# A change to a kernel

A Trainium2 kernel in raw Bass. Each change is traced through the code before it is run; then its result is given, and at the end why.

## The inputs

From the reference program:

~~~python
kernel_name = 'mk_seq_preln_d2_jaxref_r8_fc35a2'
~~~

The reference program's inputs, by name, type and shape:

~~~text
L0_attn_x: float32 [16, 256, 256]
L0_attn_wq: float32 [256, 256]
L0_attn_wk: float32 [256, 256]
L0_attn_wv: float32 [256, 256]
L0_attn_wo: float32 [256, 256]
L0_ffn_w_gate_up: float32 [2048, 256]
L0_ffn_w_down: float32 [256, 1024]
L1_attn_Wq: float32 [256, 256]
L1_attn_bq: float32 [256]
L1_attn_Wk: float32 [256, 64]
L1_attn_bk: float32 [64]
L1_attn_Wv: float32 [256, 64]
L1_attn_bv: float32 [64]
L1_attn_Wo: float32 [64, 256]
L1_attn_bo: float32 [256]
L1_ffn_Wg: float32 [8, 256]
L1_ffn_W1: float32 [8, 176, 256]
L1_ffn_W2: float32 [8, 176, 256]
L1_ffn_W3: float32 [8, 256, 176]
~~~

## The kernel

This version passes the check below. Parts that the changes do not touch are left out, as marked.

~~~python
from contextlib import ExitStack
import numpy as np
import concourse.bass as bass
from concourse import mybir
F32 = mybir.dt.float32
F32R = mybir.dt.float32r
BF16 = mybir.dt.bfloat16
I32 = mybir.dt.int32
U32 = mybir.dt.uint32
ALU = mybir.AluOpType
ACT = mybir.ActivationFunctionType
AX = mybir.AxisListType
P = 128
NSEQ, T, E = 16, 256, 256
# ... lines 15 to 26 left out
WB_CHUNK = (2 * INTER0 * NC + INTER0 // P * E) // NSEQ
UP1 = NC * 2 * HID
REST = HID - P
WD_MAIN = NEXP * (UP1 + E)
NTAIL = 9
FF_BLOCK = 2 * NC * P + E
NMAIN = WD_MAIN // FF_BLOCK
WT_CHUNK = -(-NEXP * E // NTAIL)
WMAX = max(WB_CHUNK * NSEQ, WD_MAIN)
GROUPS = ((0, 10), (10, NSEQ))
# ... lines 37 to 49 left out
TOKENS = token_groups()
NTILES = sum(g.tiles for g in TOKENS)
# ... lines 52 to 57 left out
def live(seq):
    return not isinstance(seq, int) or 0 <= seq < NSEQ
# ... lines 60 to 86 left out
def build(nc, x_in, wqkv0, wo0, w_ff0, wq1, wkv1, bq1, bkv1, wo1, bo1, w_moe, w_tail, w_gate,
          c_cos0, c_sin0, c_ident, c_mask, c_tri, c_base, c_count, c_pick, out):
    ctx = ExitStack()
    with ctx:
        def sb(name, shape, dt=F32):
            return ctx.enter_context(nc.sbuf_tensor(name, shape, dt))
        x = sb("x_res", [P, NSEQ * NT, E])
# ... lines 94 to 151 left out
        def wqkv_at(w, layer, c, c0, n):
            base = c * W0 if layer == 0 else c * E
            return w[:, base + c0:base + c0 + n]
        def wo_at(w, layer, c):
            base = NC * W0 + c * E if layer == 0 else NC * E
            return w[0:P if layer == 0 else 64, base:base + E]
# ... lines 158 to 162 left out
        def routing(R):
# ... lines 164 to 180 left out
            def v_ln(dve, s):
                dve.wait_ge(R.residual, s + 1)
                if live(s - 1):
                    dve.wait_ge(S.mv, s * 2)
                plain(dve)
                for j in range(NT):
                    nc.vector.bn_stats(R.st[:, j, :], x[:, cols(2 * s + j, 1), :].rearrange("p a e -> p (a e)"))\
                        .then_inc(S.st, 1)
                dve.wait_ge(S.st, s * 2 + 2)
                if live(s - 1):
                    dve.wait_ge(S.rs, s * 4)
                plain(dve)
                for j in range(NT):
                    nc.vector.bn_aggr(R.mv[:, j, :], R.st[:, j, :]).then_inc(S.mv, 1)
# ... lines 195 to 280 left out
            def v_index(dve, s, p):
# ... lines 282 to 285 left out
                first = [g for g, (a, _) in enumerate(GROUPS) if isinstance(s, int) and s == a]
                last = [g for g, (_, b) in enumerate(GROUPS) if isinstance(s, int) and s == b - 1]
# ... lines 288 to 325 left out
            def v_weights(dve, s):
                dve.wait_ge(S.tanh, s + 1)
                nc.vector.tensor_scalar(R.weights[:, cols(s * 4, NT)], R.th, 0.5, 0.5, ALU.mult, ALU.add)
                nc.vector.tensor_scalar(R.weights[:, cols(s * 4 + NT, NT)], R.th, -0.5, 0.5, ALU.mult, ALU.add)\
                    .then_inc(S.weights, 1)
# ... lines 331 to 348 left out
            out.S, out.v_ln, out.p_ln, out.act_xn, out.pe_xT, out.act_hi, out.v_lo = S, v_ln, p_ln, act_xn, pe_xT, act_hi, v_lo
            out.pe_scores, out.v_rank, out.pe_pos, out.v_index = pe_scores, v_rank, pe_pos, v_index
            out.act_tanh, out.v_weights, out.p_scatter = act_tanh, v_weights, p_scatter
            return out
        def experts(R, route, layer):
# ... lines 354 to 356 left out
            S.table = ctx.enter_context(nc.semaphore("e_table"))
# ... lines 358 to 369 left out
            S.stored = [ctx.enter_context(nc.semaphore(f"e_stored{k}")) for k in range(3)]
            S.gathered = [ctx.enter_context(nc.semaphore(f"e_gathered{k}")) for k in range(2)]
            S.added = ctx.enter_context(nc.semaphore("e_added"))
            S.out = ctx.enter_context(nc.semaphore("e_out"))
            G2 = 2 * HID
            items = [(s, c, j) for s in range(NSEQ) for c in range(2) for j in range(NT)]
            end_item = [4 * g.seqs[1] for g in TOKENS]
            def uses(n, k, depth):
                return len(range(k, n, depth))
# ... lines 379 to 385 stand in the diff
                o = [S.count, COUNT[g, part]]
                def linked(instruction):
                    instruction.then_inc(S.count, 1)
                    o[1] += 1
                    dve.wait_ge(S.count, o[1])
                one = slice(0, P)
                if part == 0:
                    linked(nc.vector.tensor_tensor(R.load, R.ends[one, g, :], R.base[one, g, :], ALU.subtract))
                    linked(nc.vector.tensor_scalar(R.load, R.load, 1.0 / P, None, ALU.mult))
# ... lines 395 to 406 left out
                if part == 1:
# ... lines 408 to 422 left out
                    table = R.table[0:1, :, grp.tile:grp.tile + tiles]
                    linked(nc.vector.tensor_copy(table[:, 2, :], R.local[0:1, 0:tiles]))
                    linked(nc.vector.tensor_scalar(R.expert[:, 0:tiles], R.expert[:, 0:tiles], float(NEXP - 1), None, ALU.min))
                    linked(nc.vector.tensor_scalar(R.local[:, 0:tiles], R.expert[:, 0:tiles], float(UP1), None, ALU.mult))
                    linked(nc.vector.tensor_copy(table[:, 0, :], R.local[0:1, 0:tiles]))
                    linked(nc.vector.tensor_scalar(R.local[:, 0:tiles], R.expert[:, 0:tiles], float(E), None, ALU.mult))
                    nc.vector.tensor_copy(table[:, 1, :], R.local[0:1, 0:tiles]).then_inc(S.table, 1)
# ... lines 430 to 438 left out
                    linked(nc.vector.tensor_tensor(jump[:, 1:], R.until[:, 1:], R.until[:, :NEXP - 1], ALU.subtract))
                    linked(nc.vector.tensor_tensor(
                        big, R.rows[:, mine].rearrange("p (i o) -> p i o", o=1).to_broadcast([P, items, NEXP]),
                        R.base[:, g, :].rearrange("p (o e) -> p o e", o=1).to_broadcast([P, items, NEXP]), ALU.is_ge))
                    linked(nc.vector.tensor_tensor(
                        big, big, jump.rearrange("p (o e) -> p o e", o=1).to_broadcast([P, items, NEXP]), ALU.mult))
                    linked(nc.vector.tensor_reduce(R.shift[:, 0:items], big, axis=AX.X, op=ALU.add))
                    nc.vector.tensor_tensor(R.index[:, mine], R.rows[:, mine], R.shift[:, 0:items], ALU.subtract)\
                        .then_inc(S.index, 1)
# ... lines 448 to 454 stand in the diff
                            if i == grp.tile:
                                eng.wait_ge(S.table, g + 1)
                                for p in range(2):
                                    eng.wait_ge(route.S.scattered[p], 64 * ((grp.seqs[1] + 1 - p) // 2))
                                eng.wait_ge(route.S.filled, NEXP * 16 * (g + 1))
                        if i == 0:
                            eng.wait_ge(layer["S"].up, NSEQ * INTER0 // P)
                        row = eng.value_load(R.table[0:1, 2, i:i + 1], min_val=0, max_val=SORTED - P)
                        if i >= 4:
# ... lines 464 to 470 left out
                        eng.dma_start(y_sorted[g][first:first + P, :], R.y[:, n % 3, :]).then_inc(S.stored[n % 3], 16)
                dst = out.rearrange("b (j p) e -> p (b j) e", p=P)
                for s in range(NSEQ):
                    eng.wait_ge(S.added, 4 * s + 4)
                    eng.dma_start(dst[:, 2 * s:2 * s + 2, :], x[:, 2 * s:2 * s + 2, :]).then_inc(S.out, 16)
                eng.wait_ge(S.out, 16 * NSEQ)
            XT, DOWN = 0, 2
            def up_bank(i):
                return 1 if i < NARROW or i % 2 == 0 else 3
# ... lines 480 to 487 stand in the diff
                    if k >= 3 and k - 3 < NARROW:
                        eng.wait_ge(S.hT_lo, k - 2)
# ... lines 490 to 495 stand in the diff
                def up(k):
                    eng.wait_ge(S.xT_lo, k + 1)
                    if k >= 1:
                        eng.wait_ge(S.h, k if k <= NARROW else k - 1)
                    o = ps[up_bank(k)][:, 0:G2]
                    for c in range(NC):
                        hi, lo = (t[:, k % 2, c * P:(c + 1) * P] for t in (R.xT_hi, R.xT_lo))
                        wh, wl = (w[:, bass.ds(at[k][0] + c * G2, G2)] for w in (wff_hi, wff_lo))
                        eng.matmul(o, hi, wh, start=(c == 0), stop=False)
                        eng.matmul(o, hi, wl, start=False, stop=False)
                        mm = eng.matmul(o, lo, wh, start=False, stop=(c == NC - 1))
                    mm.then_inc(S.up, 1)
                def hT(k):
                    eng.wait_ge(S.h, k + 1)
                    if k < NARROW:
                        eng.wait_ge(S.xT_lo, min(k + 3, NTILES))
                    elif k >= 1:
                        eng.wait_ge(S.hT_lo, k)
                    for c in range(2):
                        mm = eng.transpose(ps[hT_bank(k)][:, c * P:(c + 1) * P], R.h[:, k % 2, c * P:(c + 1) * P],
                                           ident[:, :])
                    mm.then_inc(S.hT_ps, 1)
                def down(k):
                    eng.wait_ge(S.hT_lo, k + 1)
                    if k >= 1:
                        eng.wait_ge(S.y, k)
                    o = ps[DOWN][:, 0:E]
                    hi, lo = (t[:, k % 2, :] for t in (R.hT_hi, R.hT_lo))
                    wh, wl = (w[:, bass.ds(at[k][1] + NEXP * UP1, E)] for w in (wff_hi, wff_lo))
                    wt = wtail[:, bass.ds(at[k][1], E)]
                    eng.matmul(o, hi[:, 0:P], wh, start=True, stop=False)
                    eng.matmul(o, hi[:, 0:P], wl, start=False, stop=False)
                    eng.matmul(o, lo[:, 0:P], wh, start=False, stop=False)
                    eng.matmul(o, hi[:, P:2 * P], wt, start=False, stop=False)
                    eng.matmul(o, lo[0:REST, P:2 * P], wtail[0:REST, bass.ds(at[k][1], E)], start=False, stop=True)\
                        .then_inc(S.down, 1)
                if i == 0:
                    eng.wait_ge(layer["S"].h, NSEQ * INTER0 // P)
# ... lines 534 to 541 stand in the diff
                    up(i)
                if i + 1 < NTILES:
                    for g, grp in enumerate(TOKENS):
                        if i + 1 == grp.tile:
                            eng.wait_ge(S.table, g + 1)
                    offsets(i + 1)
                if 1 <= i <= NTILES:
# ... lines 549 to 562 stand in the diff
                        eng.wait_ge(S.h, k - 1)
                    nc.scalar.activation(R.sg[:, k % 2, :], ps[up_bank(k)][:, 0:HID], ACT.Silu).then_inc(S.silu, 1)
                def hT(k):
                    eng.wait_ge(S.hT_ps, k + 1)
                    if k >= 2:
                        eng.wait_ge(S.down, k - 1)
                    nc.scalar.copy(R.hT_hi[:, k % 2, :], ps[hT_bank(k)][:, 0:E]).then_inc(S.hT_hi, 1)
                def y(k):
                    eng.wait_ge(S.down, k + 1)
                    if k >= 3:
# ... lines 573 to 588 stand in the diff
                done[0] += 1
                s, c, j = items[n]
                eng.wait_ge(S.gathered[s % 2], 64 * (s // 2 + 1))
                if c:
                    eng.wait_ge(S.added, n - 1)
                xs = x[:, 2 * s + j, :]
# ... lines 595 to 605 stand in the diff
                        eng.wait_ge(S.count, CLEARED)
                    else:
                        eng.wait_ge(S.hT_ps, k - 1)
                    u = ps[up_bank(k)]
                    nc.vector.tensor_tensor(R.h[:, k % 2, 0:HID], u[:, HID:G2], R.sg[:, k % 2, :], ALU.mult)
                    nc.vector.tensor_tensor(R.h[:, k % 2, P + 64:P + 64 + REST], u[:, HID + P:G2], R.sg[:, k % 2, P:HID],
                                            ALU.mult).then_inc(S.h, 1)
                def hT(k):
                    eng.wait_ge(S.hT_hi, k + 1)
                    nc.vector.tensor_tensor(R.hT_lo[:, k % 2, :], ps[hT_bank(k)][:, 0:E],
                                            R.hT_hi[:, k % 2, :].bitcast(F32), ALU.subtract).then_inc(S.hT_lo, 1)
# ... lines 617 to 630 stand in the diff
                    for _ in range(2):
                        if done[0] < end_item[0]:
                            add(eng)
            def sums(eng):
                while done[0] < len(items):
                    add(eng)
            def pool(eng):
                first = 0
                for g, grp in enumerate(TOKENS):
                    eng.wait_ge(S.index, g + 1)
                    last = grp.tile + grp.tiles
                    for k in range(3):
                        eng.wait_ge(S.stored[k], 16 * uses(last, k, 3))
                    for n in range(first, end_item[g]):
                        s, c, j = items[n]
                        w = 4 * s + NT * c + j
                        if n >= 8:
                            eng.wait_ge(S.added, n - 7)
                        nc.gpsimd.indirect_dma_start(
                            out=R.ring[:, n % 8, :], out_offset=None, in_=y_sorted[g],
# ... lines 651 to 657 stand in the diff
            R = region
            S = Names()
            S.ln_st = ctx.enter_context(nc.semaphore(f"a_ln_st"))
            S.ln_mv = ctx.enter_context(nc.semaphore(f"a_ln_mv"))
            S.ln_rs = ctx.enter_context(nc.semaphore(f"a_ln_rs"))
            S.xn = ctx.enter_context(nc.semaphore(f"a_xn"))
            S.xT_ps = ctx.enter_context(nc.semaphore(f"a_xT_ps"))
            S.xT_hi = ctx.enter_context(nc.semaphore(f"a_xT_hi"))
            S.xT_lo = ctx.enter_context(nc.semaphore(f"a_xT_lo"))
# ... lines 667 to 725 left out
            def pe_rows_begin(pe, s, p, u):
# ... lines 727 to 730 left out
                if not (isinstance(s, int) and U * s + u < 2):
# ... lines 732 to 758 left out
            def pe_main_begin(pe, s, p, u):
                if u == 0:
                    pe.wait_ge(S.max_in, (s + 1) * A.MAXIMA * 16)
                if not (isinstance(s, int) and U * s + u < 2):
# ... lines 763 to 786 left out
            def pe_av(pe, s, p, g):
# ... lines 788 to 791 left out
                if g % 2 == 0 and not (isinstance(s, int) and A.OE * s + g // 2 < 1):
# ... lines 793 to 828 left out
            def pe_step0(pe, t, p):
# ... lines 830 to 881 left out
                def xT():
                    if live(t + 3):
                        if live(t + 2):
                            pe.wait_ge(S.qkT_lo, (t + 2) * 2 + 1)
                        pe_xT(pe, t + 3, 5)
# ... lines 887 to 900 left out
                units(3, [xT, oT, av_1_and_maxima])
# ... lines 902 to 932 left out
            def act_exp(act, s, p, u):
# ... lines 934 to 936 left out
                if u % 3 == 0 and not (isinstance(s, int) and NG * s + g < 2):
# ... lines 938 to 995 left out
            def v_ln(dve, s):
                if isinstance(s, int) and s < 2:
                    dve.wait_ge(setup.x_first, 16)
                else:
                    dve.wait_ge(setup.x_rest, 16)
                if live(s - 1):
                    dve.wait_ge(S.ln_mv, s * 2)
                for j in range(NT):
                    nc.vector.bn_stats(st[:, j, :], x[:, cols(2 * s + j, 1), :].rearrange("p a e -> p (a e)"))\
                        .then_inc(S.ln_st, 1)
                dve.wait_ge(S.ln_st, s * 2 + 2)
                if live(s - 1):
                    dve.wait_ge(S.ln_rs, (s - 1) * 4 + 4)
                plain(dve)
                for j in range(NT):
                    nc.vector.bn_aggr(mv[:, j, :], st[:, j, :]).then_inc(S.ln_mv, 1)
# ... lines 1012 to 1082 left out
            def v_step0(dve, t, p):
# ... lines 1084 to 1098 left out
                if live(t + 3):
                    v_ln(dve, t + 3)
# ... lines 1101 to 1145 left out
            def p_weights(pool, n):
                pool.wait_ge(wf.in0, n * 16 + 16)
                hi, lo = (w[:, cols(n * WB_CHUNK, WB_CHUNK)] for w in (wff_hi, wff_lo))
                nc.gpsimd.tensor_copy(hi, wstage[:, 0:WB_CHUNK]).then_inc(wf.hi0, 1)
                pool.wait_ge(wf.hi0, n + 1)
                nc.gpsimd.tensor_tensor(lo, wstage[:, 0:WB_CHUNK], hi.bitcast(F32), ALU.subtract).then_inc(wf.lo0, 1)
            def p_step0(pool, t, p):
# ... lines 1153 to 1164 left out
                if live(t + 2):
                    p_weights(pool, t + 2)
                if live(t):
                    p_causal(pool, t, p, 2)
            def sp_weights(sp, n):
                if live(n - 1):
                    sp.wait_ge(wf.lo0, n)
                sp.dma_start(wstage[:, 0:WB_CHUNK], w_ff0[:, cols(n * WB_CHUNK, WB_CHUNK)]).then_inc(wf.in0, 16)
# ... lines 1173 to 1196 left out
            def sp_step0(sp, t, p):
# ... lines 1198 to 1205 left out
                if live(t + 2):
                    sp_weights(sp, t + 2)
# ... lines 1208 to 1215 left out
            return dict(pe=pe_step0, act=act_step0, dve=v_step0, pool=p_step0, sp=sp_step0, ln=S, ln_tiles=NSEQ * NT,
                        ahead=3, behind=2, first=2)
        def second_layer(R, route):
            NM = INTER0 // P
# ... lines 1220 to 1234 left out
            S.ffres = ctx.enter_context(nc.semaphore("b_ffres"))
# ... lines 1236 to 1265 left out
            S.oT_lo = ctx.enter_context(nc.semaphore("b_oT_lo"))
            S.o_ps = ctx.enter_context(nc.semaphore("b_o_ps"))
            S.residual = ctx.enter_context(nc.semaphore("b_residual"))
            DOWN, TURN, PROJ, ROWS, MAIN, OUT = 2, 3, 4, 5, 6, 7
            MAINS = (MAIN, ROWS, OUT)
            FT = slice(2, 4)
            def w_up(w, m, part, c):
                at = m * FF_BLOCK + (part * NC + c) * P
                return w[:, at:at + P]
# ... lines 1275 to 1281 stand in the diff
                return not isinstance(count, int) or count >= first
            def unit(u):
                return ("A", [2 * u, 2 * u + 1]) if u < 2 else ("B", [0, 1, 2, 3])
            def pe_f_xT(pe, n):
                pe.wait_ge(S.fxn, n * 2 + 2)
                if live(n - 3):
                    pe.wait_ge(S.qkT_lo, n - 2)
                for c in range(NC):
                    for j in range(NT):
# ... lines 1291 to 1293 left out
            def pe_up(pe, n, p, m):
                k = n * NM + m
# ... lines 1296 to 1308 left out
            def pe_down(pe, n, m):
                pe.wait_ge(S.h_lo, n * NM + m + 1)
                if m == 0 and live(n - 1):
                    pe.wait_ge(S.ffres, n)
                b = m % 4
                for j in range(NT):
                    o = ps[DOWN][:, j * E:(j + 1) * E]
                    hi, lo = (t[:, b, j * P:(j + 1) * P] for t in (R.h_hi, R.h_lo))
                    pe.matmul(o, hi, w_down(wff_hi, m), start=(m == 0 and j == 0), stop=False, skip_group_check=True)
                    pe.matmul(o, hi, w_down(wff_lo, m), start=False, stop=False, skip_group_check=True)
                    mm = pe.matmul(o, lo, w_down(wff_hi, m), start=False, stop=(m == NM - 1 and j == 1),
                                   skip_group_check=True)
                mm.then_inc(S.down, 1)
# ... lines 1322 to 1336 left out
            def pe_proj(pe, s):
                pe.wait_ge(S.xT_lo, s + 1)
                if isinstance(s, int) and s == 0:
# ... lines 1340 to 1426 left out
                for j in range(NT):
                    o = ps[OUT][:, j * E:(j + 1) * E]
                    pe.matmul(o, ones[:, :], bias[:, E:2 * E], start=True, stop=False)
                    xs = [t[0:QC, j * P:(j + 1) * P] for t in (R.oT_hi, R.oT_lo)]
                    mm = split_mm(pe, o, xs, [wo_at(t, 1, 0) for t in (wat_hi, wat_lo)], start=False, stop=True)
                mm.then_inc(S.o_ps, 1)
            def pe_step(pe, t, p):
                q = 1 - p
                for m in range(NM):
# ... lines 1436 to 1447 stand in the diff
                        if live(t - 5):
                            if live(t - 2):
                                pe.wait_ge(S.rope_terms, (t - 1) * 3)
                            route.pe_scores(pe, t - 5)
                        if live(t - 4):
                            pe_oT(pe, t - 4)
                    if m == 1:
                        if live(t - 4):
                            pe_out(pe, t - 4)
# ... lines 1457 to 1481 left out
                            pe_proj(pe, t - 1)
                    if m == 7:
                        if live(t - 3):
                            pe_oN(pe, t - 3)
                        if live(t - 4):
                            if live(t - 3):
                                pe.wait_ge(S.exps, (t - 2) * U)
                            route.pe_xT(pe, t - 4, p, MAIN)
                        if live(t - 2):
# ... lines 1491 to 1496 stand in the diff
                    act.wait_ge(S.fxT_ps, n)
                for j in range(NT):
                    nc.scalar.activation(R.xnF[:, j:j + 1, :], x[:, cols(2 * n + j, 1), :], ACT.Identity,
                                         bias=nmr[:, 2 + j:3 + j], scale=rs[:, 1, 2 + j:3 + j]).then_inc(S.fxn, 1)
            def act_f_xT(act, n, p):
                act.wait_ge(S.fxT_ps, n + 1)
                if live(n - 2):
                    act.wait_ge(S.up, (n - 1) * NM)
                nc.scalar.copy(R.xF_hi[:, p, :], ps[TURN][:, :]).then_inc(S.fxT_hi, 1)
            def act_silu(act, n, m):
                k = n * NM + m
# ... lines 1508 to 1511 left out
            def act_h(act, n, m):
                k = n * NM + m
# ... lines 1514 to 1529 left out
            def act_v(act, s, p):
                act.wait_ge(S.qkv_ps, s + 1)
                if isinstance(s, int) and s == 0:
# ... lines 1533 to 1564 left out
            def act_oT(act, s):
                act.wait_ge(S.oT_ps, s + 1)
                if live(s - 1):
                    act.wait_ge(S.o_ps, s)
                nc.scalar.copy(R.oT_hi[:, :], ps[OUT][0:QC, 0:T]).then_inc(S.oT_hi, 1)
            def main_block(k):
                b = (k + NM) % NMAIN
                return [w[:, b * FF_BLOCK:(b + 1) * FF_BLOCK] for w in (wff_hi, wff_lo, wraw)]
            def act_weights(act, k):
# ... lines 1574 to 1589 stand in the diff
                        if live(t - 4):
                            act_oT(act, t - 4)
                    if m == 1:
                        if live(t + 1):
                            act_f_xn(act, t + 1)
                    if m == 2:
                        if live(t + 1):
                            act_f_xT(act, t + 1, q)
                    if m == 3:
# ... lines 1599 to 1608 left out
                    if m == 6:
                        if live(t - 3):
                            act_o(act, t - 3)
                        if live(t - 1):
                            act_v(act, t - 1, q)
                    if m == 7:
                        if live(t - 4):
                            route.act_hi(act, t - 4, MAIN)
                        if live(t - 2):
# ... lines 1618 to 1628 stand in the diff
                for j in range(NT):
                    nc.vector.bn_stats(st[:, 2 + j, :], x[:, cols(2 * n + j, 1), :].rearrange("p a e -> p (a e)"))\
                        .then_inc(S.fln_st, 1)
                dve.wait_ge(S.fln_st, n * 2 + 2)
                if live(n - 1):
                    dve.wait_ge(S.fln_rs, n * 4)
                plain(dve)
                for j in range(NT):
                    nc.vector.bn_aggr(mv[:, 2 + j, :], st[:, 2 + j, :]).then_inc(S.fln_mv, 1)
# ... lines 1638 to 1641 left out
            def v_h(dve, n, m):
                k = n * NM + m
# ... lines 1644 to 1648 left out
            def v_h_lo(dve, n, m):
                k = n * NM + m
# ... lines 1651 to 1653 left out
            def v_f_res(dve, n):
                dve.wait_ge(S.down, n * NM + NM)
                xs = x[:, cols(2 * n, 2), :]
                nc.vector.tensor_tensor(xs, ps[DOWN][:, :].rearrange("p (j e) -> p j e", j=NT), xs,
                                        ALU.add).then_inc(S.ffres, 1)
            def v_ln(dve, s):
                dve.wait_ge(S.ffres, s + 1)
                if live(s - 1):
                    dve.wait_ge(S.ln_mv, s * 2)
                plain(dve)
                for j in range(NT):
                    nc.vector.bn_stats(st[:, j, :], x[:, cols(2 * s + j, 1), :].rearrange("p a e -> p (a e)"))\
                        .then_inc(S.ln_st, 1)
                dve.wait_ge(S.ln_st, s * 2 + 2)
                if live(s - 1):
                    dve.wait_ge(S.ln_rs, s * 4)
                plain(dve)
                for j in range(NT):
                    nc.vector.bn_aggr(mv[:, j, :], st[:, j, :]).then_inc(S.ln_mv, 1)
# ... lines 1673 to 1721 left out
                                        ALU.subtract).then_inc(S.oT_lo, 1)
            def v_res(dve, s):
                dve.wait_ge(S.o_ps, s + 1)
                xs = x[:, cols(2 * s, 2), :]
                nc.vector.tensor_tensor(xs, ps[OUT][:, :].rearrange("p (j e) -> p j e", j=NT), xs,
                                        ALU.add).then_inc(S.residual, 1)
            def v_step(dve, t, p):
                q = 1 - p
                for m in range(NM):
# ... lines 1731 to 1737 stand in the diff
                        if live(t - 5):
                            route.v_rank(dve, t - 5)
                        if live(t - 4):
                            v_oT(dve, t - 4)
                    if m == 1:
                        if live(t - 4):
                            v_res(dve, t - 4)
                    if m == 2:
                        if live(t - 1):
                            v_f_res(dve, t - 1)
                            v_ln(dve, t - 1)
                        if live(t + 1):
                            v_f_xT(dve, t + 1, q)
                    if m == 3:
                        if live(t - 4):
                            route.v_ln(dve, t - 4)
                        if live(t - 5):
                            route.v_index(dve, t - 5, q)
                    if m == 4:
                        if live(t - 2):
                            v_max(dve, t - 2, p, 0)
                    if m == 5:
                        if live(t - 2):
# ... lines 1761 to 1763 left out
                    if m == 6:
                        if live(t - 2):
                            v_max(dve, t - 2, p, 2)
                        if live(t - 5):
                            route.v_weights(dve, t - 5)
# ... lines 1769 to 1771 left out
                        if live(t - 3):
                            v_on(dve, t - 3)
                        if live(t - 4):
                            route.v_lo(dve, t - 4, MAIN)
                        if live(t - 2):
                            v_m(dve, t - 2)
                        if live(t + 2):
                            v_f_ln(dve, t + 2)
                    if live(t):
# ... lines 1781 to 1795 stand in the diff
                nc.gpsimd.tensor_tensor(rs[:, 1, a:b], rs[:, 0, a:b], half[:, a:b], ALU.pow).then_inc(sem, 1)
                pool.wait_ge(sem, k + 2)
                plain(pool)
                for j in range(a, b):
                    nc.gpsimd.tensor_scalar(nmr[:, j:j + 1], mv[:, j, 0:1], rs[:, 1, j:j + 1], -1.0,
                                            ALU.mult, ALU.mult).then_inc(sem, 1)
            def p_f_ln(pool, n):
                pool.wait_ge(S.fln_mv, n * 2 + 2)
                if live(n - 1):
# ... lines 1805 to 1822 left out
            def p_weights(pool, k):
                hi, lo, raw = main_block(k)
                pool.wait_ge(wf.hi1, k + 1)
                nc.gpsimd.tensor_tensor(lo, raw, hi.bitcast(F32), ALU.subtract).then_inc(wf.lo1, 1)
# ... lines 1827 to 1834 left out
                pool.wait_ge(wf.tail, n * 3 + 2)
                plain(pool)
                nc.gpsimd.tensor_tensor(tail, raw, tail.bitcast(F32), ALU.subtract).then_inc(wf.tail, 1)
            def p_step(pool, t, p):
                if live(t - 1):
                    p_ln(pool, t - 1)
                if live(t - 4):
                    route.p_ln(pool, t - 4)
                if live(t - 3):
# ... lines 1844 to 1861 stand in the diff
            def sp_stacks(sp, s, p):
                sp.wait_ge(S.parts_out, s * 16 + 16)
                plain(sp)
                if live(s - 2):
                    sp.wait_ge(S.main_ps, (s - 1) * U)
                    plain(sp)
                for stack, row0, lay in ((R.Q, 0, (0, 1, 0)), (R.K, QC, (0, 0, 1))):
                    for i, r in enumerate(lay):
                        src = parts[p][r, row0:row0 + QC, :].rearrange("(h d) t -> d h t", h=H)
                        sp.dma_start(stack[HD * i:HD * i + HD, p, :, :].bitcast(F32), src).then_inc(S.stacks, 16)
# ... lines 1872 to 1880 stand in the diff
                    if live(n - 1):
                        sp.wait_ge(wf.tail, n * 3)
                        plain(sp)
                    sp.dma_start(wstage[:, 0:WT_CHUNK], w_tail[:, cols(n * WT_CHUNK, WT_CHUNK)]).then_inc(wf.tail_in, 16)
                if isinstance(t, int) and t == NSEQ - 2:
# ... lines 1886 to 1892 stand in the diff
                if b < NM:
                    sp.wait_ge(S.down, NM * (NSEQ - 1) + b + 1)
                if k >= 4:
                    sp.wait_ge(wf.hi1, k - 3)
                sp.dma_start(main_block(k)[2], w_moe[:, b * FF_BLOCK:(b + 1) * FF_BLOCK])\
                    .then_inc(wf.in1[k % 4], 16)
            first, end, last = 6, 14, NSEQ + 4
            def run(eng, engine, t0=-1):
                step = dict(pe=pe_step, act=act_step, dve=v_step, pool=p_step, sp=sp_step)[engine]
                for t in range(t0, first):
                    step(eng, t, t % 2)
                with eng.Fori(first // 2, end // 2) as i:
# ... lines 1905 to 1911 stand in the diff
                    for i in range(tile_of(last, NM - 1) + 1, NTILES + 2):
                        X1[engine](eng, i)
            return dict(S=S, run=run, v_f_ln=v_f_ln, p_f_ln=p_f_ln, sp_step=sp_step)
        def first_ln(eng, engine, old, new):
            if engine == "dve":
                eng.wait_ge(old["ln"].ln_mv, old["ln_tiles"])
                new["v_f_ln"](eng, 0)
            if engine == "pool":
                new["p_f_ln"](eng, 0)
        def run_attention(eng, layer, engine, following, t0=None):
            step, ahead, behind = layer[engine], layer["ahead"], layer["behind"]
            first = layer["first"]
            end = (NSEQ - ahead) // 2 * 2
# ... lines 1925 to 1929 left out
            for t in range(end, NSEQ + behind - 1):
                step(eng, t, t % 2)
            first_ln(eng, engine, layer, following)
            step(eng, NSEQ + behind - 1, (NSEQ + behind - 1) % 2)
# ... lines 1934 to 2007 left out
        RR.rows = rb("k_rows", [P, 4 * NSEQ])
        RR.weights = rb("k_weights", [P, 4 * NSEQ])
# ... lines 2010 to 2016 left out
        RR.table = rb("k_table", [1, 3, NTILES], I32)
# ... lines 2018 to 2033 left out
        RM = Names()
# ... lines 2035 to 2047 left out
        RM.shift = scratch[:, 128:128 + 4 * NSEQ]
# ... lines 2049 to 2051 left out
        RM.table = RR.table
# ... lines 2053 to 2056 left out
        X1 = experts(RM, route, B1)
# ... lines 2058 to 2097 left out
        def _(sp):
# ... lines 2099 to 2135 left out
            X1["sp"](sp)
            end_of_phase(sp, 2)
        @block.gpsimd
        def _(pool):
# ... lines 2140 to 2155 left out
            X1["pool"](pool)
# ... lines 2157 to 2169 left out
        def _(dve):
# ... lines 2171 to 2189 left out
            X1["sums"](dve)
# ... lines 2191 to 2202 left out
def constants():
# ... lines 2204 to 2218 left out
    return {k: np.ascontiguousarray(v) for k, v in
            dict(c_cos0=np.repeat(cos, 4, axis=2), c_sin0=np.repeat(sin, 4, axis=2),
                 c_ident=ident, c_mask=mask, c_tri=tri, c_base=base, c_count=count, c_pick=pick).items()}
def kernel(**inputs):
# ... lines 2223 to 2241 left out
    arrays = dict(
# ... lines 2243 to 2261 left out
    out = nc.dram_tensor("out", (NSEQ, T, E), F32, kind="ExternalOutput").ap()
# ... lines 2263 to 2265 left out
~~~

## The check

Each version is built for the chip and then run in the instruction-level simulator with its race detector on. The run must end, and the outputs must be finite and agree with the reference within bounds. A version can fail by a data race, a semaphore race, a deadlock, NaN or inf, wrong values, a read of memory that it has not written, or a refusal by the build. The simulator fills memory that was never written with NaN and refuses most reads of bytes that still belong to an earlier tile.

## Change 1, to the kernel above

~~~diff
--- before.py
+++ after.py
@@ -379,7 +379,7 @@
             LINKED = (7, 12, 7)
             CLEARED = sum(LINKED[:2]) + 2
             COUNT = {(g, part): g * sum(LINKED) + sum(LINKED[:part]) + 2 * ((g, part) >= (0, 2)) for g in range(2) for part in range(3)}
-            NARROW = 21
+            NARROW = 18
             def v_table(dve, g, part):
                 grp = TOKENS[g]
                 steps, tiles = grp.cap // P, grp.tiles
@@ -448,7 +448,9 @@
                 assert o[1] == COUNT[g, part] + LINKED[part]
             def sp(eng):
                 for i in range(NTILES + 8):
-                    if i == 10:
+                    if i == 4:
+                        layer["sp_step"](eng, NSEQ, 0)
+                    if i == 12:
                         layer["sp_step"](eng, NSEQ + 1, 1)
                     if i < NTILES:
                         for g, grp in enumerate(TOKENS):
@@ -480,8 +482,9 @@
             def hT_bank(i):
                 return XT if i < NARROW else 5
             at = {}
-            def pe(eng, i):
-                def xT(k):
+            def pe_next(eng, i):
+                k = i + 2
+                if k < NTILES:
                     eng.wait_ge(S.loaded[k % 4], 16 * (k // 4 + 1))
                     if k >= 1:
                         eng.wait_ge(S.xT_lo, k)
@@ -490,6 +493,7 @@
                     for c in range(NC):
                         mm = eng.transpose(ps[XT][:, c * P:(c + 1) * P], R.xs[:, k % 4, c * P:(c + 1) * P], ident[:, :])
                     mm.then_inc(S.xT_ps, 1)
+            def pe(eng, i, next_too=True):
                 def offsets(k):
                     at[k] = (eng.value_load(R.table[0:1, 0, k:k + 1], min_val=0, max_val=(NEXP - 1) * UP1),
                              eng.value_load(R.table[0:1, 1, k:k + 1], min_val=0, max_val=(NEXP - 1) * E))
@@ -534,8 +538,8 @@
                     eng.wait_ge(layer["S"].ffres, NSEQ)
                     eng.wait_ge(S.table, 1)
                     offsets(0)
-                    xT(0)
-                    xT(1)
+                    pe_next(eng, -2)
+                    pe_next(eng, -1)
                     eng.wait_ge(wf.lo1, NMAIN)
                     eng.wait_ge(wf.tail, 3 * NTAIL)
                 if i < NTILES:
@@ -549,14 +553,16 @@
                     hT(i - 1)
                 if i >= 2:
                     down(i - 2)
-                if i + 2 < NTILES:
-                    xT(i + 2)
-            def act(eng, i):
-                def xT(k):
+                if next_too:
+                    pe_next(eng, i)
+            def act_next(eng, i):
+                k = i + 2
+                if k < NTILES:
                     eng.wait_ge(S.xT_ps, k + 1)
                     if k >= 2:
                         eng.wait_ge(S.up, k - 1)
                     nc.scalar.copy(R.xT_hi[:, k % 2, :], ps[XT][:, 0:E]).then_inc(S.xT_hi, 1)
+            def act(eng, i, next_too=True):
                 def silu(k):
                     eng.wait_ge(S.up, k + 1)
                     if k >= 2:
@@ -573,16 +579,16 @@
                         eng.wait_ge(S.stored[k % 3], 16 * uses(k, k % 3, 3))
                     nc.scalar.copy(R.y[:, k % 3, :], ps[DOWN][:, 0:E]).then_inc(S.y, 1)
                 if i == 0:
-                    xT(0)
-                    xT(1)
+                    act_next(eng, -2)
+                    act_next(eng, -1)
                 if i < NTILES:
                     silu(i)
                 if 1 <= i <= NTILES:
                     hT(i - 1)
                 if i >= 2:
                     y(i - 2)
-                if i + 2 < NTILES:
-                    xT(i + 2)
+                if next_too:
+                    act_next(eng, i)
             done = [0]
             def add(eng):
                 n = done[0]
@@ -595,11 +601,13 @@
                 w = 4 * s + NT * c + j
                 nc.vector.scalar_tensor_tensor(out=xs, in0=R.ring[:, n % 8, :], scalar=R.weights[:, w:w + 1], in1=xs,
                                                op0=ALU.mult, op1=ALU.add).then_inc(S.added, 1)
-            def dve(eng, i):
-                def xT(k):
+            def dve_next(eng, i):
+                k = i + 2
+                if k < NTILES:
                     eng.wait_ge(S.xT_hi, k + 1)
                     nc.vector.tensor_tensor(R.xT_lo[:, k % 2, :], ps[XT][:, 0:E], R.xT_hi[:, k % 2, :].bitcast(F32),
                                             ALU.subtract).then_inc(S.xT_lo, 1)
+            def dve(eng, i, next_too=True):
                 def h(k):
                     eng.wait_ge(S.silu, k + 1)
                     if k < 2:
@@ -617,14 +625,14 @@
                 if i == 0:
                     for k in range(2):
                         nc.vector.memset(R.h[:, k, :], 0.0).then_inc(S.count, 1)
-                    xT(0)
-                    xT(1)
+                    dve_next(eng, -2)
+                    dve_next(eng, -1)
                 if i < NTILES:
                     h(i)
                 if 1 <= i <= NTILES:
                     hT(i - 1)
-                if i + 2 < NTILES:
-                    xT(i + 2)
+                if next_too:
+                    dve_next(eng, i)
                 if i == TOKENS[1].tile:
                     eng.wait_ge(route.S.weights, NSEQ)
                 if i >= TOKENS[1].tile + 6:
@@ -651,7 +659,8 @@
                             in_offset=bass.IndirectOffsetOnAxis(ap=R.index[:, w:w + 1].bitcast(U32), axis=0))\
                             .then_inc(S.gathered[s % 2], 16)
                     first = end_item[g]
-            return dict(sp=sp, pe=pe, act=act, dve=dve, pool=pool, table=v_table, sums=sums)
+            return dict(sp=sp, pe=pe, act=act, dve=dve, pool=pool, table=v_table, sums=sums, pe_next=pe_next,
+                        act_next=act_next, dve_next=dve_next)
         def attention(region):
             A = Attn()
             H, NG, HB, U, QC = A.H, A.NG, A.HB, A.U, A.QC
@@ -1275,7 +1284,7 @@
             def w_down(w, m):
                 return w[:, (m + 1) * FF_BLOCK - E:(m + 1) * FF_BLOCK]
             def tile_of(t, m):
-                return NM * (t - NSEQ) + m - 5
+                return NM * (t - NSEQ) + m - 2
             def with_tile(t, m):
                 return isinstance(t, int) and t >= NSEQ and tile_of(t, m) >= 0
             def after(count, first):
@@ -1436,12 +1445,12 @@
                     if live(t):
                         pe_up(pe, t, p, m)
                     if m < 2:
-                        if live(t - 1):
+                        if live(t - 1) and live(t):
                             pe_down(pe, t - 1, NM - 2 + m)
                     elif m > 2 and live(t):
                         pe_down(pe, t, m - 2)
                     if with_tile(t, m):
-                        X1["pe"](pe, tile_of(t, m))
+                        X1["pe"](pe, tile_of(t, m), next_too=False)
                     if m == 0:
                         if live(t - 2):
                             pe_qkT(pe, t - 2)
@@ -1491,6 +1500,11 @@
                             pe_mT(pe, t - 2, p)
                     if m == 2 and live(t):
                         pe_down(pe, t, 0)
+                    if with_tile(t, m):
+                        X1["pe_next"](pe, tile_of(t, m))
+                    if isinstance(t, int) and t == NSEQ - 1 and m == NM - 1:
+                        pe_down(pe, t, NM - 2)
+                        pe_down(pe, t, NM - 1)
             def act_f_xn(act, n):
                 act.wait_ge(S.fln_rs, n * 4 + 4)
                 if live(n - 1):
@@ -1574,16 +1588,16 @@
                 hi, _, raw = main_block(k)
                 act.wait_ge(wf.in1[k % 4], 16 * (k // 4 + 1))
                 nc.scalar.copy(hi, raw).then_inc(wf.hi1, 1)
-            HI_AT = {(15, 0): 0, (15, 1): 1, (15, 5): 2, (15, 6): 3, (15, 7): 4, (16, 0): 5, (16, 1): 6, (16, 2): 7,
-                     (16, 3): 8, (16, 4): 9}
-            LO_AT = {(16, 1): 6, (16, 2): 7, (16, 3): 8, (16, 4): 9}
+            HI_AT = {(14, 6): (0,), (14, 7): (1,), (15, 4): (2,), (15, 5): (3,), (15, 6): (4,), (15, 7): (5, 6),
+                     (16, 0): (7, 8), (16, 1): (9,)}
+            LO_AT = {(16, 0): (6, 7), (16, 1): (8, 9)}
             def act_step(act, t, p):
                 q = 1 - p
                 for m in range(NM):
                     if live(t):
                         act_silu(act, t, m)
                     if with_tile(t, m):
-                        X1["act"](act, tile_of(t, m))
+                        X1["act"](act, tile_of(t, m), next_too=False)
                     if m == 0:
                         if live(t - 2):
                             act_qkT(act, t - 2)
@@ -1618,11 +1632,14 @@
                             act_m(act, t - 2)
                     if live(t):
                         act_h(act, t, m)
+                    if with_tile(t, m):
+                        X1["act_next"](act, tile_of(t, m))
                     if m == 3 and live(t - 3):
                         for u in range(U):
                             act_exp(act, t - 3, u)
                     if isinstance(t, int) and (t, m) in HI_AT:
-                        act_weights(act, HI_AT[t, m])
+                        for k in HI_AT[t, m]:
+                            act_weights(act, k)
             def v_f_ln(dve, n):
                 if live(n - 1):
                     dve.wait_ge(S.fln_mv, n * 2)
@@ -1731,7 +1748,7 @@
                     if live(t):
                         v_h(dve, t, m)
                     if with_tile(t, m):
-                        X1["dve"](dve, tile_of(t, m))
+                        X1["dve"](dve, tile_of(t, m), next_too=False)
                     if m == 0:
                         if live(t - 2):
                             v_qkT(dve, t - 2)
@@ -1781,15 +1798,18 @@
                         v_h_lo(dve, t, m)
                     if isinstance(t, int) and t == 0 and m in (2, 4, 6):
                         prepare_layer1(dve, (m - 2) // 2)
+                    if with_tile(t, m):
+                        X1["dve_next"](dve, tile_of(t, m))
                     if isinstance(t, int) and (t, m) in LO_AT:
-                        v_weights(dve, LO_AT[t, m])
+                        for k in LO_AT[t, m]:
+                            v_weights(dve, k)
                     if isinstance(t, int) and (t, m) in TABLE_AT:
                         X1["table"](dve, *TABLE_AT[t, m])
             def v_weights(dve, k):
                 hi, lo, raw = main_block(k)
                 dve.wait_ge(wf.hi1, k + 1)
                 nc.vector.tensor_tensor(lo, raw, hi.bitcast(F32), ALU.subtract).then_inc(wf.lo1, 1)
-            TABLE_AT = {(15, 4): (0, 0), (15, 6): (0, 1), (18, 4): (0, 2), (20, 4): (1, 0), (20, 5): (1, 1), (20, 7): (1, 2)}
+            TABLE_AT = {(14, 5): (0, 0), (15, 1): (0, 1), (18, 4): (0, 2), (20, 4): (1, 0), (20, 5): (1, 1), (20, 7): (1, 2)}
             def rstd(pool, sem, k, a, b):
                 nc.gpsimd.tensor_scalar(rs[:, 0, a:b], mv[:, a:b, 1], EPS, None, ALU.add).then_inc(sem, 1)
                 pool.wait_ge(sem, k + 1)
@@ -1844,18 +1864,24 @@
                     p_causal(pool, t - 3)
                 if live(t - 5):
                     route.p_scatter(pool, t - 5, 1 - p)
+                if isinstance(t, int) and t == NSEQ - 1:
+                    p_weights(pool, 2)
+                    p_weights(pool, 3)
                 if live(t - 1):
                     p_rope(pool, t - 1)
                 if live(t + 2):
                     p_f_ln(pool, t + 2)
+                if isinstance(t, int) and t == NSEQ - 2:
+                    p_weights(pool, 0)
+                    p_weights(pool, 1)
                 if not isinstance(t, int) or 0 <= t - 5 < NTAIL:
                     p_tail(pool, t - 5)
                 for g, (_, b) in enumerate(GROUPS):
                     if isinstance(t, int) and t - 5 == b - 1:
                         route.p_fill(pool, g)
                 if isinstance(t, int) and t == NSEQ - 1:
-                    for k in range(NMAIN - len(LO_AT)):
-                        p_weights(pool, k)
+                    p_weights(pool, 4)
+                    p_weights(pool, 5)
             def sp_out(sp, s, p):
                 sp.wait_ge(S.qkT_lo, s + 1)
                 sp.dma_start(parts[p].rearrange("r p t -> p r t"), R.split[:, :, :].bitcast(F32)).then_inc(S.parts_out, 16)
@@ -1872,9 +1898,6 @@
             def sp_step(sp, t, p):
                 if live(t - 2):
                     sp_out(sp, t - 2, p)
-                    if isinstance(t, int) and t == NSEQ:
-                        sp_weights(sp, 8)
-                        sp_weights(sp, 9)
                     sp_stacks(sp, t - 2, p)
                 if not isinstance(t, int) or 0 <= t - 5 < NTAIL:
                     n = t - 5
@@ -1886,7 +1909,7 @@
                     sp_weights(sp, 0)
                     sp_weights(sp, 1)
                 if isinstance(t, int) and t == NSEQ - 1:
-                    for k in range(2, 8):
+                    for k in range(2, NMAIN):
                         sp_weights(sp, k)
             def sp_weights(sp, k):
                 b = (k + NM) % NMAIN
@@ -1905,7 +1928,7 @@
                     step(eng, i * 2, 0)
                     step(eng, i * 2 + 1, 1)
                 for t in range(end, last + 1):
-                    if engine == "sp" and t == NSEQ + 1:
+                    if engine == "sp" and t == NSEQ:
                         return
                     step(eng, t, t % 2)
                 if engine != "pool":
~~~

### Trace

1. Hunks in order.
- NARROW goes from 21 to 18. It sets `up_bank`, `hT_bank` and the waits on `S.xT_lo`, `S.hT_lo` and `S.h`.
- Expert `sp`: `sp_step(16)` now runs at i == 4 and `sp_step(17)` at i == 12.
- PE, ACT and DVE: `xT` leaves the bodies and becomes `pe_next`, `act_next`, `dve_next`, with k = i + 2. Bank XT and semaphores `S.xT_ps`, `S.xT_hi`, `S.xT_lo` are involved.
- The returned dict gains the three names.
- `tile_of` goes from -5 to -2.
- PE step: the downs of sequence 15 for m = 6, 7 move from (16,0), (16,1) to the end of (15,7). Tiles run with `next_too=False`, and `pe_next` follows.
- ACT and DVE steps: the same split of tiles. `HI_AT` and `LO_AT` become tuples, and weights are converted earlier.
- `TABLE_AT` moves the first two tables to (14,5) and (15,1).
- Pool: `p_weights` 0 to 5 are redistributed over t = 14 and t = 15.
- sp: weights 2 to 9 are all issued at t = 15, and `run` returns at t == 16.

2. NARROW. For i < 18, `up_bank` is 1 and `hT_bank` is 0. From 18 on, up alternates 3 and 1 and hT uses bank 5. tile_of(20,7) = 32 + 7 - 2 = 37. Tile 18 falls at (18,4), while attention for the last sequences still runs. Banks 3 (TURN) and 5 (ROWS) need attention to be past them. `pe_f_xT` stops at n = 15, so TURN has no later feed-forward use. `pe_rows` serves a recent sequence, and its placement in the step is not printed. Under the old numbers tile 21 came at 8(t-16)+m-5 = 21, which is (19,2). Under the new ones tile 18 is at (18,4), six slots earlier. The ROWS work that matters is in lines left out, so this stays open.

3. Weight order. `main_block(k)` gives b = (k + 8) % 10, so k = 0, 1 map to blocks 8 and 9, and k = 2..9 to blocks 0..7. `sp_weights(k)` waits `S.down >= 8*15 + b + 1` for b < 8, then `wf.hi1 >= k - 3` for k >= 4. Can ACT block on a down that PE has not reached?
- (15,4) converts k = 2, which needs down(15,0), issued by PE at the end of m = 2.
- (15,5) converts k = 3, needing down 1 at m = 3. (15,6) converts k = 4, needing down 2 at m = 4.
- (15,7) converts 5 and 6, needing downs 3 and 4 at m = 5 and 6. `act_h(15,7)` stands before `act_weights`, so down 7 is not starved.
- (16,0) converts 7 and 8, needing down 5 (m = 7) and down 6 (end of (15,7)). (16,1) converts 9, needing down 7.
The in-flight limit also holds: k = 9 waits `hi1 >= 6`, and k = 5 has long been counted by then. `in1[0]` carries k = 0, 4, 8, each issued after the previous conversion. This chain moves.

4. `lo1` increments. Pool does 0,1 at t = 14, 2,3 and 4,5 at t = 15. DVE does 6,7 at (16,0) and 8,9 at (16,1). The total is 10 = NMAIN, which matches `eng.wait_ge(wf.lo1, NMAIN)`, and a total of ten requires all of them. At (16,0) DVE waits `hi1 >= 7` and `>= 8`, which ACT provides at (15,7) and (16,0). That part closes.

5. Downs at (15,7). `pe_down(15,7)` waits `S.h_lo >= 128`. DVE issues `v_h_lo(15,7)` at its m = 7, fed by `act_h` and `v_h` of the same slot. Both need `pe_up(15,7)`, earlier on PE. The guard `live(t - 1) and live(t)` drops the old copies at t = 16, since live(16) is false, so `S.down` ends at 128 with no duplicate.

6. Tables. (14,5) follows `v_index(dve, 9)` at (14,3), the last sequence of group (0,10). (15,1) precedes `v_index(10)`. The COUNT bases are 0 and 7, and CLEARED = 19 + 2 = 21 with the two memsets at tile 0. Part (0,2) at (18,4) comes after the memsets. Counts agree. Whether the scratch-backed names are free at (14,5) cannot be read from the printed lines.

7. First expert tile. tile_of(16,2) = 0 + 2 - 2 = 0, so tile 0 moves from (16,5) to (16,2). In PE's slot (16,2), `X1["pe"](pe, 0, next_too=False)` executes, under i == 0:
`eng.wait_ge(layer["S"].ffres, NSEQ)`
and only after it `offsets(0)`, `pe_next(eng, -2)`, `pe_next(eng, -1)`. So the first transpose into ps[XT], and the first `S.xT_ps`, need ffres >= 16.

8. Who brings ffres to 16? `v_f_res(dve, n)` increments `S.ffres` once for each sequence. Its call is `if m == 2: if live(t - 1): v_f_res(dve, t - 1)`. For n = 15 that is t = 16, m = 2, the very slot of tile 0. After t = 15 the count is 15.

9. Order inside DVE's slot (16,2). `live(16)` is false, so `v_h` is skipped. Next comes
`if with_tile(t, m): X1["dve"](dve, tile_of(t, m), next_too=False)`
and only afterwards the `if m == 0`, `if m == 1`, `if m == 2` blocks. `X1["dve"]` with i = 0 does two memsets, then `dve_next(eng, -2)`: k = 0, `eng.wait_ge(S.xT_hi, 1)`. The `next_too=False` flag does not skip these preamble calls, as they sit under `if i == 0`.

10. Who gives `S.xT_hi` 1? `act_next(eng, -2)` on ACT, after `eng.wait_ge(S.xT_ps, 1)`. That increment comes from PE's `pe_next(eng, -2)`, behind the ffres wait. The cycle is: DVE waits xT_hi, ACT waits xT_ps, PE waits ffres = 16, and ffres needs `v_f_res(15)`, later in DVE's own stream. Each engine executes its own stream in order, and the Trainium skill's PSUM page describes the VectorE queue as strict FIFO, so the later add cannot pass the wait. In the old code tile 0 was at (16,5), after `v_f_res(15)` at (16,2), so the cycle did not exist.

11. Could another increment open it? `S.ffres` is incremented in `v_f_res` only, among the printed lines, and `v_ln` merely waits on it. With `S.down` already 128, nothing but its place in the stream holds `v_f_res(15)` back. `pe_next` loads wait `S.loaded[0] >= 16`, which sp can satisfy at i = 0, so sp is not the blocker.

12. sp. `sp_step(16)` at i == 4 waits `qkT_lo >= 15`. `v_qkT(14)` is at (16,0) on DVE, before the stall. sp later waits for more tiles and also stops. Pool's `p_ln(15)` waits on the layer-norm statistics that come after `v_f_res`, so it stops too.

13. Weighing. The bank reuse in step 2 and the table placement in step 6 are possible races on lines partly unseen. The cycle of steps 7 to 10 is certain on every schedule, at step t = 16, before tile 18. The forecast is a hang at (16,2), with PE, ACT and DVE waiting on each other.

Verdict before the run: it deadlocks (chance of passing: 3 in 100).

### Result

The version deadlocked.

~~~text
DeadlockException: Deadlock detected!
simulate(): machine quiescent with 10 timeline(s) still parked — deadlock:
  Core 0: PE waits for DVE, DVE waits for ACT, ACT waits for PE.
  The program has branches, so an instruction said to be still to come may never run.
  Core 0: PE is stuck at I-14033 (EventSemaphore, just before kernel.py:498): b_ffres (Sem196) is 15 and must be >= 16. DVE I-8212 (TensorTensor, kernel.py:1674) would add 1, but comes 5 instructions after I-8204, where DVE is stuck.
  Core 0: DVE is stuck at I-8204 (TensorTensor, kernel.py:608): e_xT_hi (Sem238) is 0 and must be >= 1. ACT I-5046 (TensorCopy, kernel.py:564) would add 1, but ACT is stuck at it; 77 more instructions would add to it.
  Core 0: ACT is stuck at I-5046 (TensorCopy, kernel.py:564): e_xT_ps (Sem237) is 0 and must be >= 1. PE I-14054 (Matmult, kernel.py:494) would add 1, but comes 8 instructions after I-14033, where PE is stuck; 77 more instructions would add to it.
  Core 0: SP is stuck at I-19621 (FusedRegOps, just before kernel.py:467): e_xT_ps (Sem237) is 0 and must be >= 1. PE I-14054 (Matmult, kernel.py:494) would add 1, but comes 8 instructions after I-14033, where PE is stuck; 77 more
~~~

## Trying a fix

Steps 7 to 10 found it: PE waits for `b_ffres` 16 at 15, DVE for `e_xT_hi`, ACT for `e_xT_ps`. The `- 2` in `tile_of` set it off. Tile 0 must follow `v_f_res(15)`; `- 3` supplies that on every engine.

~~~diff
--- before.py
+++ after.py
@@ -1285,5 +1285,5 @@
                 return w[:, (m + 1) * FF_BLOCK - E:(m + 1) * FF_BLOCK]
             def tile_of(t, m):
-                return NM * (t - NSEQ) + m - 2
+                return NM * (t - NSEQ) + m - 3
             def with_tile(t, m):
                 return isinstance(t, int) and t >= NSEQ and tile_of(t, m) >= 0
~~~

Tile 0 now stands at (16,3), after `v_f_res(15)` at (16,2), so `S.ffres` reaches 16 before DVE waits for `S.xT_hi`. It stays two slots earlier than `- 5` put it, and `tile_of(last, NM - 1) + 1` follows the shift. The new order for `sp_step` at i == 12 closes too. Banks 3 and 5 from tile 18 at (18,5), and scratch at (14,5), rest on left-out lines and may hide a race. Chance of passing: 64 in 100.

The patched version passed the check.

The run confirms that the one-line patch cures the ring; it was not run on a chip. It gives up one of the three slots by which tile 0 had moved earlier. By the printed code, moving `v_f_res(15)` ahead of `X1["dve"]` in slot (16,2) would break the ring as well. "from tile 18 at (18,5)" is a slot early: the experts first write banks 3 and 5 in tile 19's slot, (18,6), by `up(19)` and `hT(18)`.

## Why change 1 failed

The deciding rule comes from the code and the message: each engine takes its own stream in order. The PSUM page adds that the VectorE queue is strict FIFO. Before the change `- 5` put tile 0 at m = 5, past the residual add; that placement was the protection. A chip would hang as well, since nothing else printed makes that increment.

The trace in hindsight. The forecast was right, by the true cause. Steps 7 to 10 decided it, and SP parked much as step 12 broadly expected. The weight chain (downs 121 to 128, ten `lo1` increments), tile 18 at (18,4) before the patch and the COUNT bases recount correctly.

Step 2 (bank 5 reuse), step 5 (all that `act_h` and `v_h` wait for), step 6 (scratch names) and step 12's claim about Pool's `p_ln(15)` rested on left-out lines. The patched version keeps `NARROW = 18` and the table placement, with the tiles one slot later, and the simulator found no fault in these two; that settles nothing about the chip, nor about the banks with tile 18 at (18,4).

To carry over. When a pipeline's start moves earlier into another phase's steps, take each wait in its first-trip preamble and find the slot, and the place within that slot, where the other engine issues the last increment. If that engine must first wait, directly or through other engines, for something issued after that wait, the streams form a ring.
